# A change to a kernel

A Trainium2 kernel in raw Bass. Each change is traced through the code before it is run; then its result is given, and at the end why.

## The inputs

From the reference program:

~~~python
kernel_name = 'mk_flamingo_gated_d1_seqx_r4_1cbab5'
~~~

The reference program's inputs, by name, type and shape:

~~~text
x: float32 [2, 1024, 256]
ctx_1024: float32 [2, 64, 256]
g_xattn: float32 [1]
g_ffn: float32 [1]
L0_xattn_Wq: float32 [256, 1024]
L0_xattn_Wk: float32 [256, 1024]
L0_xattn_Wv: float32 [256, 1024]
L0_xattn_Wo: float32 [1024, 256]
L0_xattn_bo: float32 [256]
L0_ffn_gate_w: float32 [256, 8]
L0_ffn_w1: float32 [8, 256, 1024]
L0_ffn_b1: float32 [8, 1024]
L0_ffn_w2: float32 [8, 1024, 256]
L0_ffn_b2: float32 [8, 256]
~~~

## The kernel

This version passes the check below. Parts that the changes do not touch are left out, as marked.

~~~python
import concourse.bass as bass
from concourse import mybir
from contextlib import ExitStack
def gated_cross_attention_moe_kernel(nc, x, xT, ctx_tokens, g_xattn, g_ffn, Wq, Wk, Wv, Wo, bo,
                                     gate_w, w1, b1, w2, b2, out):
    f32 = mybir.dt.float32
    f32r = mybir.dt.float32r
    u32 = mybir.dt.uint32
    i32 = mybir.dt.int32
    ALU = mybir.AluOpType
    ACT = mybir.ActivationFunctionType
    AX = mybir.AxisListType.X
    ds = bass.ds
    P = 128
    B, M, D = ctx_tokens.shape
    S = out.shape[0] // B
# ... lines 17 to 22 left out
    TB = S // P
    KD = D // P
    NP = HD // P
    NF = F // P
    HM = H * M
    CH = 512
    NCH = S // CH
    BANK = 512
    NQ = B * TOP
# ... lines 32 to 35 left out
    def x_block(b, t0, t1):
        first = next(n for n, (part, u0, u1) in enumerate(_X_BLOCKS) if part == b and u0 <= t0 and t1 <= u1)
# ... lines 38 to 40 left out
    out_rows = out.rearrange("(b p t) d -> p b t d", b=B, t=TB)
    cursor = [(nc.sbuf_base + 63) // 64 * 64]
    def place(name, shape, dtype=f32, at=None):
        size = 4
        for n in shape[1:]:
            size *= n
        offset = cursor[0] if at is None else at[0]
        t = nc.alloc_sbuf_tensor_at(name, shape, dtype, offset=offset)
        (cursor if at is None else at)[0] = offset + (size + 31) // 32 * 32
        return t
# ... lines 51 to 59 left out
    ve_p = place("ve_p", [P, TB])
    nu_p = place("nu_p", [P, TB])
    ve_x = place("ve_x", [P, NT])
    ve_y = place("ve_y", [P, NT])
    dm = place("dm", [P, TB])
    nu = place("nu", [P, TB])
# ... lines 66 to 91 left out
    bo_rows = place("bo_rows", [M, D])
    warm_w = place("warm_w", [P, P])
    warm = place("warm", [1, 2])
    b2_rows = place("b2_rows", [E, D])
    mixT = place("mixT", [E, P])
    cursor[0] = (cursor[0] + 63) // 64 * 64
    first = [cursor[0]]
    wk_sb = place("wk_sb", [P, KD, HD], at=first)
    wv_sb = place("wv_sb", [P, KD, HD], at=first)
    wo_sb = place("wo_sb", [P, NP, D], at=first)
    wqT = place("wqT", [P, NP, D], at=first)
    kT_sb = place("kT_sb", [P, NP, B, M], at=first)
    vT_sb = place("vT_sb", [P, NP, B, M], at=first)
    ctx_sb = place("ctx_sb", [P, D], at=first)
    ctxT = place("ctxT", [P, KD, P], at=first)
    XT0, XT1 = 6, 14
    raw_home = [cursor[0]]
    xs = [place("xs0", [P, XT1 - XT0, KD, P], at=raw_home)]
    spread = [place("spread0", [P, 2, P, TB - XT0], at=raw_home)]
    assert raw_home[0] <= cursor[0] + 2 * KD * HD * 4
    spread_home = [cursor[0] + 3 * KD * HD * 4]
    spread.append(place("spread1", [P, 2, P, NT - TB], at=spread_home))
    assert spread_home[0] <= cursor[0] + 4 * KD * HD * 4
    first2 = [cursor[0]]
    stage_w1 = [place("stage_w1_0", [P, KD, F], at=first2)]
    stage_w2 = [place("stage_w2_0", [P, NF, D], at=first2)]
    w1_hi = place("w1_hi", [P, KD, F], f32r, at=first2)
    w1_lo = place("w1_lo", [P, KD, F], f32r, at=first2)
    w2_hi = [place("w2_hi_0", [P, NF, D], f32r, at=first2)]
    w2_lo = [place("w2_lo_0", [P, NF, D], f32r, at=first2)]
    w1_home = first2[0] - 4 * KD * F * 4
    first3 = [first2[0]]
    traw_home = [first2[0]]
    oT = place("oT", [P, KD, S], at=first2)
    yb = place("yb", [P, 2, D], at=first3)
    xs.append(place("xs1", [P, NT - XT1, KD, P], at=first3))
    assert first3[0] <= first2[0]
    HF = F // 2
# ... lines 130 to 136 stand in the diff
    a_hi = place("a_hi", [P, KD, B * HM], f32r, at=second)
    a_lo = place("a_lo", [P, KD, B * HM], f32r, at=second)
    vw = place("vw", [P, B * NP, 2 * D], f32r, at=second)
    sx_home = [second[0]]
    sx = place("sx", [P, 2, HM], at=second)
    third = [second[0]]
    pT_hi = place("pT_hi", [P, 2, NP, P], f32r, at=second)
    pT_lo = place("pT_lo", [P, 2, NP, P], f32r, at=second)
    xT_hi = place("xT_hi", [P, 2, KD, P], f32r, at=second)
    xT_lo = place("xT_lo", [P, 2, KD, P], f32r, at=second)
    xn = place("xn", [P, 2, D], at=second)
    yT_home = second[0]
    yT_hi = place("yT_hi", [P, KD, NT * P], f32r, at=second)
    yT_lo = place("yT_lo", [P, KD, NT * P], f32r, at=second)
    t_hi = place("t_hi", [P, 4, CH], f32r, at=second)
    t_lo = place("t_lo", [P, 4, CH], f32r, at=second)
    late_home = [second2[0]]
    stage_w1.append(place("stage_w1_1", [P, KD, F], at=second2))
    stage_w2.append(place("stage_w2_1", [P, NF, D], at=second2))
    wx_lo = [place("wx_lo_0", [P, NB, HF], f32r, at=late_home)]
    snap_late = place("snap_2", [P, CH], at=late_home)
    assert late_home[0] <= second2[0]
    wx_hi.append(place("wx_hi_1", [P, NB, HF], f32r, at=second2))
    snap.append(place("snap_1", [P, CH], at=second2))
    w2_hi.append(place("w2_hi_1", [P, NF, D], f32r, at=second2))
    w2_lo.append(place("w2_lo_1", [P, NF, D], f32r, at=second2))
    h_hi = place("h_hi", [P, 4, CH], f32r, at=second2)
    traw = [place("traw_0", [P, 4, CH], at=second2), place("traw_1", [P, 4, CH], at=traw_home)]
    assert second2[0] <= sx_home[0]
    gel = place("gel", [P, 4, CH], at=sx_home)
    assert sx_home[0] <= third[0]
    h_lo = place("h_lo", [P, 4, CH], f32r, at=third)
    wx_lo.append(place("wx_lo_1", [P, NB, HF], f32r, at=third))
    assert third[0] <= yT_home
    snap.append(snap_late)
    def as_f32(ap):
        return ap.bitcast(f32)
    stack = ExitStack()
    with stack:
        ps = stack.enter_context(nc.psum_tensor("ps", [P, 8, BANK], f32))
# ... lines 177 to 185 left out
        mixT_done, mixT_ready, b2_done, b2_added = (sem(n) for n in ("mixT_done", "mixT_ready", "b2_done", "b2_added"))
# ... lines 187 to 212 left out
        h_done, gelu_done, hhi_ready, hlo_ready, w2_done = (
            sem(n) for n in ("h_done", "gelu_done", "hhi_ready", "hlo_ready", "w2_done"))
        prod_done, snap_done, csum_done = (sem(n) for n in ("prod_done", "snap_done", "csum_done"))
        sum_ready, wx_hi_done, wx_lo_done = (sem(n) for n in ("sum_ready", "wx_hi_done", "wx_lo_done"))
        w2x_hi_done, w2x_lo_done, hhi_by_act = (sem(n) for n in ("w2x_hi_done", "w2x_lo_done", "hhi_by_act"))
        t_raw, t_hi_done, t_lo_done = (sem(n) for n in ("t_raw", "t_hi_done", "t_lo_done"))
        FREE_BANKS, FREE_GELS, FREE_SPLITS = 2, 4, 4
# ... lines 220 to 229 left out
        UNITS = NF // 2
        LAST = (NQ - 1) * UNITS - 1
        N0 = NCH * NF
        TURN, FINAL = UNITS, 2 * UNITS
        ALPHA, BETA, DELTA, SPARE = 4, 5, 6, 7
        A11, A12, A22, S1, S2, S3, S4 = range(NB)
        T1, T3, T2, T4 = range(4)
        C11, C22, C12, C21 = range(4)
        WX_ORDER = [A22, A11, A12, S1, S3, S2, S4]
# ... lines 239 to 247 left out
        def columns(b, col):
            return ds((b * NCH + chunk_of(b, col)) * CH, CH)
        def part_of(i):
            return {C11: (0, 0), C22: (1, 1), C12: (0, 1), C21: (1, 0)}[i]
# ... lines 252 to 254 left out
        def h_of(g, i):
            return N0 + 4 * g + i
        def products(g, k):
            return NB * g + k
# ... lines 259 to 262 left out
        def raw_block(w, blk):
            k, half = {A11: (0, 0), A12: (1, 0), A22: (1, 1), S1: (1, 1), S3: (0, 1), S2: (0, 0), S4: (1, 0)}[blk]
            return w[:, k, half * HF:(half + 1) * HF]
        T_END = NT - CH // P
        TILE_HOME = [(2, 0), (2, D), (3, 0), (SPARE, 0)]
        def tile_acc(j):
            bank, c0 = TILE_HOME[j]
            return ps[:, bank, c0:c0 + D]
        def back_bank(pair):
            return (DELTA, BETA, DELTA, BETA, BETA, DELTA)[pair]
        def sum_is_through(eng, b, c):
            if b == 0:
                eng.wait_ge(w2_done, FREE_SPLITS + h_of(TURN - 1, (C21, C12)[c]) + 1)
            else:
                eng.wait_ge(w2_done, FREE_SPLITS + h_of(LAST, 0) + 2)
                eng.wait_ge(oTT_done, TB // 2)
        oT0_ready, oT1_ready, oTT_done, x2_done, stored = (
            sem(n) for n in ("oT0_ready", "oT1_ready", "oTT_done", "x2_done", "stored"))
# ... lines 281 to 286 left out
        GRP_BANK = dict(zip(groups, [0, 1, 2, 3, 4, 5, 6, 0, 1, 2, 3, 4, 6, 4, 5, 0, 6] + [0, 1] * len(LATE)))
# ... lines 288 to 309 left out
        X_PARTS = [(0, TB // 2), (TB // 2, TB), (TB, NT)]
        X_BY_DVE = X_PARTS[1][0]
        SPREAD_PARTS = [(XT0, TB), (TB, NT)]
# ... lines 313 to 321 left out
        def wait_pos(eng, s, v):
            if v > 0:
                eng.wait_ge(s, v)
        block = stack.enter_context(nc.Block())
        @block.sync
        def _(sp):
            def load_x(i, b, t0, t1):
                sp.dma_start(xt[:, b * TB + t0:b * TB + t1, :], x_block(b, t0, t1)).then_inc(ld_x[i], 16)
# ... lines 330 to 332 left out
            load_x(1, 0, 2, TB // 2)
# ... lines 334 to 339 left out
            load_x(2, 0, TB // 2, TB)
            sp.dma_start(wo_sb[:, :, :], Wo.rearrange("(k p) n -> p k n", p=P)).then_inc(ld_wo, 16)
            sp.dma_start(bo_rows[:, :], bo.rearrange("(o n) -> o n", o=1).broadcast_to([M, D])).then_inc(ld_bo, 16)
            load_x(3, 1, 0, TB)
# ... lines 344 to 359 left out
            for q in range(NQ):
# ... lines 361 to 363 left out
                elif q == TOP:
# ... lines 365 to 378 left out
                if q == NQ - 1:
                    sp.wait_ge(w2x_lo_done, counted(q, 0, 2))
                sp.dma_start(stage_w2[stage][:, :, :],
                             w2[ds(e, 1), :, :].rearrange("o (k p) n -> p (o k) n", p=P)).then_inc(staged_w2[stage], 16)
            for i in range(T_END // 2):
                b, t = i * 2 // TB, i * 2 % TB
                sp.wait_ge(x2_done, i + 1)
                sp.dma_start(out_rows[:, b, t:t + 2, :], xt[:, i * 2:i * 2 + 2, :]).then_inc(stored, 16)
            sp.wait_ge(tile_ready, 1)
            sp.dma_start(out_rows[:, B - 1, T_END - TB:T_END - TB + 2, :], xt[:, T_END:T_END + 2, :]).then_inc(stored, 16)
            for t in range(T_END + 2, NT):
                sp.wait_ge(tile_ready, t - T_END)
                sp.dma_start(out_rows[:, B - 1, t - TB:t - TB + 1, :], xt[:, t:t + 1, :]).then_inc(stored, 16)
            sp.wait_ge(stored, 16 * (NT // 2 + 1))
        @block.gpsimd
        def _(pool):
# ... lines 395 to 462 left out
            for t in range(TB, NT):
# ... lines 464 to 468 left out
                pool.wait_ge(xc_ready, NT + t - TB)
# ... lines 470 to 472 left out
        def _(act):
# ... lines 474 to 476 left out
            def y_high(t, bank, c0, until):
                act.wait_ge(yT_done, until)
                for k in range(KD):
                    last = nc.scalar.activation(yT_hi[:, k, t * P:(t + 1) * P],
                                                ps[:, bank, c0 + k * P:c0 + (k + 1) * P],
                                                ACT.Copy, accum_out=ysum[:, k, t:t + 1])
# ... lines 483 to 486 left out
            def w1_high(half):
                cols = slice(half * F // 2, (half + 1) * F // 2)
                act.wait_ge(staged_half[half], 16)
                nc.scalar.activation(w1_hi[:, :, cols], stage_w1[0][:, :, cols], ACT.Copy).then_inc(w_hi_done, 1)
            def w2_high(half):
# ... lines 492 to 494 left out
                nc.scalar.activation(w2_hi[0][:, rows, :], stage_w2[0][:, rows, :], ACT.Copy,
# ... lines 496 to 500 left out
            def group(kind, i):
                n = number[(kind, i)]
                bank = ps[:, GRP_BANK[(kind, i)], :]
                if kind in ("kT", "vT"):
                    act.wait_ge(grp_done, n + 1)
                    dst = kT_sb if kind == "kT" else vT_sb
                    nc.scalar.activation(dst[:, 4 * i:4 * i + 4, :, :].rearrange("p m b j -> p (m b j)"), bank, ACT.Copy,
                                         scale=SCALE if kind == "kT" else 1.0).then_inc(grp_act, 1)
                if kind == "A":
                    act.wait_ge(grp_done, n + 1)
                    nc.scalar.activation(a_part(a_hi, i), bank.rearrange("p (m b x) -> p m b x", m=4, b=B),
                                         ACT.Copy).then_inc(grp_hi, 1)
                if kind == "VW":
# ... lines 514 to 518 left out
                    nc.scalar.activation(vw[:, 2 * i:2 * i + 2, 0:D], bank.rearrange("p (m n) -> p m n", m=2),
                                         ACT.Copy, scale=tg[:, 0:1]).then_inc(grp_hi, 1)
            def x_high(t):
# ... lines 522 to 526 left out
                src = ps[:, 7, 0:D].rearrange("p (k i) -> p k i", k=KD) if t < XT0 else x_raw(t)
                nc.scalar.activation(xT_hi[:, t % 2, :, :], src, ACT.Copy).then_inc(xhi_ready, 1)
# ... lines 529 to 551 left out
            def step(s, par):
                t = s - 2
                if active(t):
                    for half in range(2):
# ... lines 556 to 558 left out
                        nc.scalar.activation(pT_hi[:, par, 4 * half:4 * half + 4, :],
                                             ps[:, 4 + half, :].rearrange("p (m i) -> p m i", m=4),
                                             ACT.Copy).then_inc(phi_ready, 1)
# ... lines 562 to 592 left out
            def finish(b, c):
# ... lines 594 to 596 left out
                nc.scalar.activation(oT[:, 0, c * CH:(c + 1) * CH], ps[:, 2 * c, :], ACT.Identity,
                                     bias=b2sel[:, b, 0:1]).then_inc(oT0_ready, 1)
            act.sem_inc(gelu_done, FREE_BANKS)
            def y_high_1(t):
                y_high(t, 6 + t % 2, 0, t + 1)
            def high(n):
                act.wait_ge(gelu_done, n + 1 + FREE_BANKS)
                act.wait_ge(w2_done, n + 1)
                nc.scalar.activation(h_hi[:, n % 4, :], gel[:, n % 4, :], ACT.Copy).then_inc(hhi_by_act, 1)
            def block_high(q, i):
# ... lines 607 to 610 left out
                if q == NQ - 1:
                    act.wait_ge(prod_done, products(TURN, 0))
                nc.scalar.activation(wx_hi[slot][:, blk, :], raw_block(stage_w1[stage], blk),
                                     ACT.Copy).then_inc(wx_hi_done, 1)
            def rows_high(q, part):
                slot, stage, rows = q % TOP, stage_of(q), slice((1 - part) * UNITS, (2 - part) * UNITS)
                act.wait_ge(staged_w2[stage], 16 if q == 1 else 16 * q)
                act.wait_ge(w2_done, FREE_SPLITS + NCH * NF * (q - 1))
                nc.scalar.activation(w2_hi[slot][:, rows, :], stage_w2[stage][:, rows, :], ACT.Copy,
                                     scale=swt[:, q:q + 1]).then_inc(w2x_hi_done, 1)
            def differences_high(b, i):
                n = T_ORDER[i]
                act.wait_ge(t_raw, 8 * b + T_STEP[n])
                if b > 0:
                    act.wait_ge(prod_done, products(TURN - 1, {T2: 3, T1: 4, T3: 5, T4: 7}[n]))
                nc.scalar.activation(t_hi[:, n, :], traw[b][:, n, :], ACT.Copy).then_inc(t_hi_done, 1)
            def along_expert_0(n):
                if n in Y_AT:
                    y_high_1(Y_AT[n])
                if n == SHARES_AT:
                    route(1)
                if n == 8:
                    rows_high(1, 0)
                if n == 9:
                    block_high(1, RAW)
                if n == 10:
                    block_high(1, RAW + 1)
                if n == 11:
                    block_high(1, RAW + 2)
                    block_high(1, RAW + 3)
                if n in (12, 13):
                    differences_high(0, 2 * (n - 12))
                    differences_high(0, 2 * (n - 12) + 1)
                if n == 14:
                    rows_high(1, 1)
            for n in range(N0):
                act.wait_ge(h_done, n + 1)
                act.wait_ge(hlo_ready, n + 1)
                h_bank = EARLY_BANK[n] if n < 3 else 4 + n % 2
                nc.scalar.activation(gel[:, n % 4, :], ps[:, h_bank, :], ACT.Gelu,
                                     bias=b1sel[:, 0, 0, n % NF:n % NF + 1]).then_inc(gelu_done, 1)
                if n == 0:
                    w2_high(1)
                    act.wait_ge(out_done, NT)
                high(n)
                along_expert_0(n)
                if n == NF - 1:
                    for f in BETWEEN:
                        if f in Y_BETWEEN:
                            y_high_1(Y_BETWEEN[f])
                        if f - BETWEEN[0] < RAW:
                            block_high(1, f - BETWEEN[0])
            act.wait_ge(sel_ready, B)
# ... lines 664 to 678 stand in the diff
                                     scale=1.0 if i in (C11, C12) else -1.0).then_inc(gelu_done, 1)
            def unit(g):
                q, by_act = expert_of(g), g < FINAL
                snapshot(g, 0, ALPHA)
                if g == 0:
                    block_high(q + 1, 0)
                    block_high(q + 1, 1)
                if g == 1:
                    rows_high(q + 1, 0)
                if g == 2:
                    block_high(q + 1, RAW + 2)
                    block_high(q + 1, RAW + 3)
                if g == TURN + 1:
                    block_high(q + 1, 0)
                    block_high(q + 1, 1)
                if g == TURN + 2:
                    rows_high(q + 1, 0)
                if g == TURN + 3:
                    block_high(q + 1, RAW + 2)
                    block_high(q + 1, RAW + 3)
                gelu(g, C11)
                snapshot(g, 1, ALPHA)
                if by_act:
                    high(h_of(g, C11))
                snapshot(g, 2, DELTA)
                if g == 0:
                    block_high(q + 1, 2)
                if g == 1:
                    block_high(q + 1, RAW)
                    block_high(q + 1, RAW + 1)
                if g == 2:
                    rows_high(q + 1, 1)
                if g == TURN - 1:
                    differences_high(1, 0)
                    differences_high(1, 1)
                if g == TURN:
                    finish(0, 1)
                if g == TURN + 1:
# ... lines 717 to 722 left out
                gelu(g, C22)
                if by_act:
                    high(h_of(g, C22))
                gelu(g, C12)
# ... lines 727 to 731 left out
                if by_act:
                    high(h_of(g, C12))
                    high(h_of(g, C21))
                if g == TURN - 1:
                    differences_high(1, 3)
            for g in range(LAST + 1):
# ... lines 738 to 740 left out
        def _(dve):
# ... lines 742 to 746 left out
            def norm(t0, t1, mean, rstd, var, parts=range(4)):
# ... lines 748 to 761 left out
                for part in (1, 2, 3):
                    if part in parts:
# ... lines 764 to 779 left out
            def group(kind, i):
                n = number[(kind, i)]
                bank = ps[:, GRP_BANK[(kind, i)], :]
                if kind == "ctxT":
                    dve.wait_ge(grp_done, n + 1)
                    nc.vector.tensor_copy(ctxT[:, :, :], bank[:, 0:D].rearrange("p (k i) -> p k i", k=KD)).then_inc(grp_dve, 1)
                if kind == "vT":
                    dve.wait_ge(grp_done, n + 1)
                    nc.vector.tensor_copy(vT_sb[:, 4 * i:4 * i + 4, :, :].rearrange("p m b j -> p (m b j)"),
                                          bank).then_inc(grp_dve, 1)
                if kind == "A":
                    dve.wait_ge(grp_hi, HI_AT[(kind, i)])
                    nc.vector.tensor_tensor(a_part(a_lo, i), bank.rearrange("p (m b x) -> p m b x", m=4, b=B),
                                            as_f32(a_part(a_hi, i)), ALU.subtract).then_inc(grp_dve, 1)
                if kind == "VW":
                    dve.wait_ge(tg_ready, 1)
                    dve.wait_ge(grp_hi, HI_AT[(kind, i)])
                    nc.vector.scalar_tensor_tensor(vw[:, 2 * i:2 * i + 2, D:2 * D],
                                                   bank.rearrange("p (m n) -> p m n", m=2), tg[:, 0:1],
# ... lines 799 to 805 left out
            def x_low(t):
                q = t % 2
                src = ps[:, 7, 0:D].rearrange("p (k i) -> p k i", k=KD)
                dve.wait_ge(xhi_ready, t + 1)
                nc.vector.tensor_tensor(xT_lo[:, q, :, :], src, as_f32(xT_hi[:, q, :, :]),
# ... lines 811 to 815 left out
            x_stats(1, range(2, TB // 2))
# ... lines 817 to 826 left out
            x_stats(2, range(TB // 2, TB))
            def step(s, par):
# ... lines 829 to 866 left out
                if active(t) and t >= 2:
                    q = (par + 1) % 2
                    dve.wait_ge(xhi_ready, t + 1)
                    src = ps[:, 7, 0:D].rearrange("p (k i) -> p k i", k=KD) if t < XT0 else x_raw(t)
                    nc.vector.tensor_tensor(xT_lo[:, q, :, :], src, as_f32(xT_hi[:, q, :, :]),
# ... lines 872 to 900 left out
                if s in (2, 3):
                    x_stats(3, range(TB + 4 * (s - 2), TB + 4 * (s - 2) + 4))
# ... lines 903 to 940 left out
            def y_low(t, bank, c0, until):
                dve.wait_ge(yhi_ready, until)
                nc.vector.tensor_tensor(yT_lo[:, :, t * P:(t + 1) * P],
                                        ps[:, bank, c0:c0 + D].rearrange("p (k i) -> p k i", k=KD),
                                        as_f32(yT_hi[:, :, t * P:(t + 1) * P]), ALU.subtract).then_inc(ylo_ready, 1)
            def route_means(b):
                link(nc.vector.tensor_reduce(rep[:, :], ysum[:, :, b * TB:(b + 1) * TB], AX, ALU.add))
# ... lines 948 to 998 left out
            def block_sum(q, i):
                blk = WX_ORDER[RAW + i]
                nxt = stage_w1[stage_of(q)]
                other, spent = {S1: (S3, A22), S3: (S2, None), S2: (S1, A11), S4: (S2, A12)}[blk]
                if spent is not None:
                    dve.wait_ge(wx_lo_done, counted(q, WX_ORDER.index(spent) + 1, NB))
# ... lines 1005 to 1008 left out
            def block_low(q, i):
                blk, slot = WX_ORDER[i], q % TOP
                dve.wait_ge(wx_hi_done, counted(q, i + 1, NB))
                if q == TOP and i == 0:
                    dve.wait_ge(wx_lo_done, NB)
                    dve.wait_ge(w2x_lo_done, 2)
                nc.vector.tensor_tensor(wx_lo[slot][:, blk, :], raw_block(stage_w1[stage_of(q)], blk),
                                        as_f32(wx_hi[slot][:, blk, :]), ALU.subtract).then_inc(wx_lo_done, 1)
            def rows_low(q, part):
                slot, rows = q % TOP, slice((1 - part) * UNITS, (2 - part) * UNITS)
                dve.wait_ge(w2x_hi_done, counted(q, part + 1, 2))
                nc.vector.scalar_tensor_tensor(w2_lo[slot][:, rows, :], stage_w2[stage_of(q)][:, rows, :],
                                               swt[:, q:q + 1], as_f32(w2_hi[slot][:, rows, :]), ALU.mult,
                                               ALU.subtract).then_inc(w2x_lo_done, 1)
# ... lines 1023 to 1026 left out
            def differences(b, i):
                t1, t2, t3, t4 = (traw[b][:, n, :] for n in (T1, T2, T3, T4))
                if i == 0:
                    dve.wait_ge(ylo_ready, (b + 1) * TB)
# ... lines 1031 to 1057 left out
            def split(n):
                dve.wait_ge(gelu_done, n + 1 + FREE_BANKS)
                dve.wait_ge(w2_done, n + 1)
                nc.vector.tensor_copy(h_hi[:, n % 4, :], gel[:, n % 4, :]).then_inc(hhi_ready, 1)
                dve.wait_ge(hhi_ready, n + 1 - h_of(FINAL, 0))
                nc.vector.tensor_tensor(h_lo[:, n % 4, :], gel[:, n % 4, :], as_f32(h_hi[:, n % 4, :]),
                                        ALU.subtract).then_inc(hlo_ready, 1)
            def remainder(g, i):
                if g < FINAL:
                    low(h_of(g, i))
                else:
                    split(h_of(g, i))
# ... lines 1070 to 1106 left out
                if n == 14:
                    block_low(1, RAW + 3)
                    differences_low(0, 1)
                    differences_low(0, 2)
                if n == 15:
                    rows_low(1, 0)
                    rows_low(1, 1)
            def second_residual(pair):
                tiles = xt[:, 2 * pair:2 * pair + 2, :]
                dve.wait_ge(oTT_done, pair + 1)
                nc.vector.tensor_tensor(tiles, ps[:, back_bank(pair), :].rearrange("p (t d) -> p t d", t=2), tiles,
                                        ALU.add).then_inc(x2_done, 1)
            def b2_mix():
                dve.wait_ge(mixT_done, 1)
                nc.vector.tensor_copy(mixT[:, :], ps[0:E, DELTA, 0:P]).then_inc(mixT_ready, 1)
            def b2_row():
                dve.wait_ge(b2_done, 1)
                tiles = xt[:, T_END:NT, :]
                row = ps[:, BETA, 0:D].unsqueeze(1).broadcast_to([P, NT - T_END, D])
                nc.vector.tensor_tensor(tiles, row, tiles, ALU.add).then_inc(b2_added, 1)
            def finish(b, c):
                sum_is_through(dve, b, c)
                if b == 0 and c == NCH - 1:
                    dve.wait_ge(t_lo_done, 4 * B)
                nc.vector.tensor_scalar(oT[:, 1, c * CH:(c + 1) * CH], ps[:, 2 * c + 1, :], b2sel[:, b, 1:2],
                                        None, ALU.add).then_inc(oT1_ready, 1)
            for n in range(N0):
                low(n)
                along_expert_0(n)
                if n == NF - 1:
                    for f in BETWEEN:
                        if f in Y_BETWEEN:
                            y_low_1(Y_BETWEEN[f])
                        if f - BETWEEN[0] < RAW:
                            block_low(1, f - BETWEEN[0])
                        if f == BETWEEN[1]:
                            differences(0, 4)
                        if f == BETWEEN[3]:
# ... lines 1145 to 1151 stand in the diff
                                        ALU.add).then_inc(csum_done, 1)
            def unit(g):
                q = expert_of(g)
                if g > 0:
                    remainder(g - 1, C21)
                if g == TURN:
# ... lines 1158 to 1164 stand in the diff
                    differences(1, 0)
                if g == 1:
                    block_sum(q + 1, 0)
                    block_sum(q + 1, 1)
                    block_low(q + 1, 2)
                if g == 2:
                    block_low(q + 1, RAW)
                    block_low(q + 1, RAW + 1)
                    differences(1, 5)
                if g == TURN - 1:
                    block_low(q + 1, RAW + 3)
                    rows_low(q + 1, 0)
                if g == TURN:
                    differences_low(1, 3)
                    rows_low(q, 1)
                if g == TURN + 1:
                    block_low(q + 1, 0)
                    block_low(q + 1, 1)
                if g == TURN + 2:
                    block_sum(q + 1, 1)
                    block_sum(q + 1, 2)
                if g == TURN + 3:
                    block_low(q + 1, RAW)
                    block_low(q + 1, RAW + 1)
                    rows_low(q + 1, 0)
                if g == FINAL:
                    b2_mix()
                    rows_low(q, 1)
                if g in (FINAL + 1, FINAL + 2):
                    second_residual(2 * (g - FINAL - 1))
                remainder(g, C11)
                if g == 1:
                    differences(1, 3)
                if g == TURN - 1:
# ... lines 1199 to 1210 stand in the diff
                    differences(1, 1)
                    differences(1, 2)
                if g == 1:
                    block_sum(q + 1, 2)
                    block_sum(q + 1, 3)
                    differences(1, 4)
                if g == 2:
                    block_low(q + 1, RAW + 2)
                    differences(1, 6)
                    differences(1, 7)
                if g == TURN - 1:
                    differences_low(1, 1)
                if g == TURN:
                    finish(0, 0)
                if g == TURN + 1:
                    block_low(q + 1, 2)
                    block_sum(q + 1, 0)
                if g == TURN + 2:
                    block_sum(q + 1, 3)
                if g == TURN + 3:
                    block_low(q + 1, RAW + 2)
                remainder(g, C12)
            for g in range(LAST + 1):
                unit(g)
            remainder(LAST, C21)
            finish(B - 1, 0)
            for pair in (TB // 2, TB // 2 + 1):
                second_residual(pair)
            dve.wait_ge(b2_added, 1)
            dve.wait_ge(tile_done, 1)
            pair = xt[:, T_END:T_END + 2, :]
            nc.vector.tensor_tensor(pair, ps[:, TILE_HOME[0][0], :].rearrange("p (t d) -> p t d", t=2), pair,
                                    ALU.add).then_inc(tile_ready, 1)
            for t in range(T_END + 2, NT):
                dve.wait_ge(tile_done, t - T_END)
                nc.vector.tensor_tensor(xt[:, t, :], tile_acc(t - T_END), xt[:, t, :], ALU.add).then_inc(tile_ready, 1)
        @block.tensor
        def _(pe):
# ... lines 1249 to 1257 left out
            def group(kind, i):
                bank = ps[:, GRP_BANK[(kind, i)], :]
                if GRP_BEFORE[(kind, i)]:
                    wait_group_read(pe, *GRP_BEFORE[(kind, i)])
                if kind == "ctxT":
                    pe.wait_ge(ident_ready, 1)
                    pe.wait_ge(ld_ctx, 16)
                    for k in range(KD):
                        last = nc.tensor.transpose(bank[:, k * P:(k + 1) * P], ctx_sb[:, k * P:(k + 1) * P], ident[:, :])
                if kind in ("kT", "vT"):
# ... lines 1268 to 1270 left out
                    for m in range(4):
                        for k in range(KD):
                            c0 = (4 * i + m) * P
                            last = mm(bank[:, m * P:(m + 1) * P], w_sb[:, k, c0:c0 + P], ctxT[:, k, :],
# ... lines 1275 to 1319 left out
            def step(s, par):
# ... lines 1321 to 1364 left out
                if active(t):
# ... lines 1366 to 1377 left out
                    boff = (t // TB) * HM
# ... lines 1379 to 1396 left out
                if active(t):
                    if t % TB == 0:
                        wait_group_read(pe, "VW", 4 * (t // TB) + 3)
                    wait_pos(pe, x1_done, t - 1)
                    bm = (t // TB) * NP
# ... lines 1402 to 1405 left out
                        if m == 3 and s in Y_AFTER:
                            pe.wait_ge(ylo_ready, Y_AFTER[s])
                            y_transpose(Y_AFTER[s], 7, D)
                        vh, vl = (vw[:, ds(bm + m, 1), c * D:(c + 1) * D].rearrange("p o n -> p (o n)") for c in range(2))
                        last = three(acc, pT_hi[:, par, m, :], pT_lo[:, par, m, :], vh, vl, m == 0, m == NP - 1)
                    last.then_inc(out_done, 1)
            def y_transpose(t, bank, c0):
                pe.wait_ge(y_ready, t + 1)
                for k in range(KD):
                    last = nc.tensor.transpose(ps[:, bank, c0 + k * P:c0 + (k + 1) * P],
                                               yb[:, t % 2, k * P:(k + 1) * P], ident[:, :])
                last.then_inc(yT_done, 1)
            def route(b):
                pe.wait_ge(rep_ready, b + 1)
                pe.wait_ge(ylo_ready, (b + 1) * TB)
                pe.wait_ge(ld_gate, 16)
                for k in range(KD):
                    last = mm(ps[:, LOGITS[b], D:D + E], repb[:, k, :], gate_sb[:, k, :], start=(k == 0), stop=(k == KD - 1))
                last.then_inc(logits_done, 1)
            def first_layer(c, f):
                n, tok = c * NF + f, c * CH
                h_bank = EARLY_BANK[f] if n < 3 else 4 + f % 2
                if n >= OWN_BANK:
                    pe.wait_ge(gelu_done, n + 1)
                for k in range(KD):
                    hi, lo = (w[:, k, f * P:(f + 1) * P] for w in (w1_hi, w1_lo))
                    last = three(ps[:, h_bank, :], hi, lo, yT_hi[:, k, ds(tok, CH)], yT_lo[:, k, ds(tok, CH)],
                                 k == 0, k == KD - 1)
                last.then_inc(h_done, 1)
            run_steps(step)
            pe.wait_ge(plo_ready, 2 * NT)
            pe.sem_inc(w2_done, FREE_SPLITS)
            def token_tile(g, i, j):
                q, f, n = expert_of(g), piece_of(g, i)[0], h_of(g, i)
                first, last = q == TOP and f == 0, (g, i) == (LAST, C21)
                slot, toks, acc = q % TOP, slice(j * P, (j + 1) * P), tile_acc(j)
                hi, lo = h_hi[:, n % 4, toks], h_lo[:, n % 4, toks]
                mm(acc, hi, w2_hi[slot][:, f, :], start=first and j != 1, stop=False, skip_group_check=True)
# ... lines 1444 to 1455 stand in the diff
                    pe.wait_ge(hlo_ready, n + 1 + FREE_GELS)
                hi, lo = (w[:, f, d * P:(d + 1) * P] for w in (w_hi, w_lo))
                last = three(ps[:, c * KD + d, :], hi, lo, h_hi[:, n % 4, :], h_lo[:, n % 4, :], start, stop)
                if d == KD - 1:
                    last.then_inc(w2_done, 1)
            def second_layer(c, f):
                for d in range(KD):
                    second_layer_half(c, f, c * NF + f, d, w2_hi[0], w2_lo[0], f == 0, False)
            def behind_unit(g, part):
                if g == 0:
                    f, c = NF - BEHIND + part // KD, NCH - 1
                    second_layer_half(c, f, c * NF + f, part % KD, w2_hi[0], w2_lo[0], False, False)
                    return
                half_of(g - 1, part // KD, part % KD)
            def half_of(g, i, d):
                (f, c), q, n = piece_of(g, i), expert_of(g), h_of(g, i)
                slot = q % TOP
                if g % UNITS == 0 and i == C11 and d == 0:
                    pe.wait_ge(w2x_lo_done, counted(q, 2, 2))
                if g == TURN and i in (C11, C22) and d == 0:
                    pe.wait_ge(oT0_ready, (C11, C22).index(i) + 1)
                    pe.wait_ge(oT1_ready, (C11, C22).index(i) + 1)
                if q < TOP:
                    second_layer_half(c, f, n, d, w2_hi[slot], w2_lo[slot], False, (g, i) == (TURN - 1, (C21, C12)[c]))
                    return
                if c == 0:
                    second_layer_half(c, f, n, d, w2_hi[slot], w2_lo[slot], q == TOP and f == UNITS, (g, i) == (LAST, C12))
                    return
                if d == 0:
                    pe.wait_ge(hlo_ready, n + 1 + FREE_GELS)
                for j in (2 * d, 2 * d + 1):
                    last = token_tile(g, i, j)
                if d == KD - 1:
                    last.then_inc(w2_done, 1)
            def back(pair):
# ... lines 1491 to 1498 stand in the diff
                                               oT[:, j % KD, t0:t0 + P], ident[:, :])
                last.then_inc(oTT_done, 1)
            def y_transpose_1(t):
                if t == TB:
                    pe.wait_ge(x1_done, NT)
                if t == TB + 1:
                    pe.wait_ge(gelu_done, FREE_BANKS + 3)
                pe.wait_ge(ylo_ready, max(TB, t - 1))
                y_transpose(t, 6 + t % 2, 0)
            for c in range(NCH):
                for f in range(NF):
                    if c == 0:
                        if f < 3:
                            continue
                        if f == NF // 2:
                            pe.wait_ge(w_lo_done, 2)
                    first_layer(c, f)
                    if c * NF + f in Y_AT:
                        y_transpose_1(Y_AT[c * NF + f])
                    if c == 0 and f == BEHIND:
                        pe.wait_ge(w_lo_done, 3)
                    if f >= BEHIND:
                        second_layer(c, f - BEHIND)
                    if c * NF + f == PICK_AT:
                        route(1)
                if c == 0:
                    for f in BETWEEN:
                        if f == NF // 2:
                            pe.wait_ge(w_lo_done, PIECES0)
                        second_layer(c, f)
                        y_transpose_1(Y_BETWEEN[f])
            def weights(g, blk):
                if g % UNITS == 0:
                    pe.wait_ge(wx_lo_done, counted(expert_of(g), WX_ORDER.index(blk) + 1, NB))
                slot, cols = expert_of(g) % TOP, slice(g % UNITS * P, (g % UNITS + 1) * P)
                return wx_hi[slot][:, blk, cols], wx_lo[slot][:, blk, cols]
            def tokens(g, k, col):
                cols = columns(batch_of(g), col)
                return yT_hi[:, k, cols], yT_lo[:, k, cols]
            def differences(g, n):
                if g in (0, TURN):
                    pe.wait_ge(t_lo_done, 4 * batch_of(g) + T_ORDER.index(n) + 1)
                return t_hi[:, n, :], t_lo[:, n, :]
            def product(bank, w, y, start, stop):
                acc = ps[:, bank, :]
                mm(acc, w[0], y[0], start=start, stop=False, skip_group_check=True)
                mm(acc, w[0], y[1], start=False, stop=False, skip_group_check=True)
                mm(acc, w[1], y[0], start=False, stop=stop, skip_group_check=True).then_inc(prod_done, 1)
            def product_1(g):
                pe.wait_ge(gelu_done, FREE_BANKS + h_of(g, 0) - (g == 0))
                if g == TURN:
# ... lines 1550 to 1569 stand in the diff
                    pe.wait_ge(x2_done, 2 * (g - FINAL - 1) + 1)
                product(DELTA, weights(g, S1), differences(g, T1), True, False)
            def product_7(g):
                pe.wait_ge(snap_done, 3 * g + 2)
                product(ALPHA, weights(g, S3), differences(g, T3), False, False)
            def product_3(g):
# ... lines 1576 to 1590 stand in the diff
                behind_unit(g, 5)
                product_7(g)
                behind_unit(g, 6)
                product_3(g)
                behind_unit(g, 7)
                product_4(g)
            def unit(g):
                backs = g - FINAL - 1 if g in (FINAL + 1, FINAL + 2) else None
                behind_unit(g, 0)
                if g in (0, 1, TURN + 1):
                    behind_unit(g, 1)
                product_1(g)
                if g not in (0, 1, TURN + 1):
                    behind_unit(g, 1)
                if backs is not None:
# ... lines 1606 to 1613 stand in the diff
                behind_unit(g, 4)
                if backs is not None:
                    back(2 * backs + 1)
                if g == FINAL:
                    b2_row()
                product_7(g)
                behind_unit(g, 5)
                product_3(g)
                behind_unit(g, 6)
                product_4(g)
                behind_unit(g, 7)
            def last_tiles(g):
                for i in (C22, C12):
                    for d in range(KD):
                        half_of(g, i, d)
                for d in range(KD):
                    half_of(g, C11, d)
                for pair in (TB // 2, TB // 2 + 1):
                    back(pair)
                pe.wait_ge(hlo_ready, h_of(g, C21) + 1 + FREE_GELS)
                for j in range(CH // P):
                    last = token_tile(g, C21, j)
                    if j > 0:
                        last.then_inc(tile_done, 1)
            for g in range(LAST + 1):
                if g == TURN:
                    unit_at_turn(g)
                else:
                    unit(g)
            last_tiles(LAST)
_INS = ["x", "ctx_1024", "g_xattn", "g_ffn", "L0_xattn_Wq", "L0_xattn_Wk", "L0_xattn_Wv", "L0_xattn_Wo",
        "L0_xattn_bo", "L0_ffn_gate_w", "L0_ffn_w1", "L0_ffn_b1", "L0_ffn_w2", "L0_ffn_b2"]
_X_BLOCKS = [(0, 0, 2), (0, 2, 4), (0, 4, 8), (1, 0, 8)]
def _laid_out(a, name):
    import numpy as _np
    if name == "xT":
        b, s, d = a.shape
        a = a.reshape(b, 128, s // 128, d // 128, 128).transpose(4, 0, 2, 3, 1)
        a = a.reshape(128, b * s // 128, d // 128, 128)
# ... lines 1653 to 1682 left out
~~~

## The check

Each version is built for the chip and then run in the instruction-level simulator with its race detector on. The run must end, and the outputs must be finite and agree with the reference within bounds. A version can fail by a data race, a semaphore race, a deadlock, NaN or inf, wrong values, a read of memory that it has not written, or a refusal by the build. The simulator fills memory that was never written with NaN and refuses most reads of bytes that still belong to an earlier tile.

## Change 1, to the kernel above

~~~diff
--- before.py
+++ after.py
@@ -130,7 +130,7 @@
     NB = 7
     wx_home = [w1_home]
     wx_hi = [place("wx_hi_0", [P, NB, HF], f32r, at=wx_home)]
-    snap = [place("snap_0", [P, CH], at=wx_home)]
+    snap = [None]
     assert wx_home[0] <= w1_home + 2 * KD * F * 4
     second = [max(first[0], first2[0])]
     second2 = [second[0]]
@@ -664,15 +664,25 @@
             act.wait_ge(mix_ready, B)
             def snapshot(g, k, bank):
                 act.wait_ge(prod_done, products(g, (1, 3, 4)[k]))
-                nc.scalar.activation(snap[k][:, :], ps[:, bank, :], ACT.Copy).then_inc(snap_done, 1)
+                if k == 0 and g == FINAL + 1:
+                    act.wait_ge(b2_added, 1)
+                if k == 0 and g in (FINAL + 2, FINAL + 3):
+                    act.wait_ge(x2_done, 2 * (g - FINAL - 1))
+                if k == 2 and g == 0:
+                    act.wait_ge(w2x_lo_done, 2)
+                dst = ps[:, BETA, :] if k == 0 else snap[k][:, :]
+                nc.scalar.activation(dst, ps[:, bank, :], ACT.Copy).then_inc(snap_done, 1)
             def gelu(g, i):
                 n, f = h_of(g, i), piece_of(g, i)[0]
                 if i == C21:
                     act.wait_ge(prod_done, products(g, NB))
                     src = ps[:, ALPHA, :]
+                elif i == C11:
+                    act.wait_ge(prod_done, products(g, 2))
+                    src = ps[:, BETA, :]
                 else:
-                    act.wait_ge(csum_done, 3 * g + (C11, C22, C12).index(i) + 1)
-                    src = snap[{C11: 0, C22: 2, C12: 1}[i]][:, :]
+                    act.wait_ge(csum_done, 2 * g + (C22, C12).index(i) + 1)
+                    src = snap[{C22: 2, C12: 1}[i]][:, :]
                 act.wait_ge(hlo_ready, n + 1)
                 nc.scalar.activation(gel[:, n % 4, :], src, ACT.Gelu,
                                      bias=b1sel[:, batch_of(g), expert_of(g) % TOP, f:f + 1],
@@ -1145,7 +1155,7 @@
                             differences(0, 5)
                             block_sum(1, 0)
             def block_total(g, k):
-                bank, part, product = ((BETA, 0, 2), (ALPHA, 2, 5), (DELTA, 1, 6))[k]
+                bank, part, product = ((ALPHA, 2, 5), (DELTA, 1, 6))[k]
                 dve.wait_ge(prod_done, products(g, product))
                 dve.wait_ge(snap_done, 3 * g + part + 1)
                 nc.vector.tensor_tensor(snap[part][:, :], ps[:, bank, :], snap[part][:, :],
@@ -1158,7 +1168,6 @@
                     differences_low(1, 2)
                 if g == FINAL:
                     block_low(q, RAW + 3)
-                block_total(g, 0)
                 if g == 0:
                     differences_low(0, 3)
                     block_low(q + 1, 0)
@@ -1199,12 +1208,12 @@
                     differences_low(1, 0)
                 if g == TURN:
                     finish(0, 1)
-                block_total(g, 1)
+                block_total(g, 0)
                 if g in (FINAL + 1, FINAL + 2):
                     second_residual(2 * (g - FINAL - 1) + 1)
                 if g == FINAL:
                     b2_row()
-                block_total(g, 2)
+                block_total(g, 1)
                 remainder(g, C22)
                 if g == 0:
                     block_low(q + 1, 1)
@@ -1444,12 +1453,12 @@
                 mm(acc, hi, w2_lo[slot][:, f, :], start=False, stop=False, skip_group_check=True)
                 return mm(acc, lo, w2_hi[slot][:, f, :], start=False, stop=last, skip_group_check=True)
             def b2_mix():
-                pe.wait_ge(csum_done, 3 * FINAL)
+                pe.wait_ge(csum_done, 2 * FINAL)
                 nc.tensor.transpose(ps[0:E, DELTA, 0:P], mix[:, TOP, :], ident[:, :]).then_inc(mixT_done, 1)
             def b2_row():
                 pe.wait_ge(ld_b2, 16)
                 pe.wait_ge(mixT_ready, 1)
-                pe.wait_ge(csum_done, 3 * FINAL + 1)
+                pe.wait_ge(gelu_done, FREE_BANKS + h_of(FINAL, C11) + 1)
                 mm(ps[:, BETA, 0:D], mixT[:, :], b2_rows[:, :], start=True, stop=True).then_inc(b2_done, 1)
             def second_layer_half(c, f, n, d, w_hi, w_lo, start, stop):
                 if d == 0:
@@ -1491,8 +1500,11 @@
                 ready = NCH if pair < TB // 2 else NCH + 1
                 pe.wait_ge(oT0_ready, ready)
                 pe.wait_ge(oT1_ready, ready)
-                pe.wait_ge(csum_done, (3 * (FINAL + 1), 3 * (FINAL + 1) + 1, 3 * (FINAL + 2), 3 * (FINAL + 2) + 1,
-                                       3 * LAST + 1, 3 * LAST + 3)[pair])
+                unit_of = FINAL + 1 + pair // 2
+                if back_bank(pair) == BETA:
+                    pe.wait_ge(gelu_done, FREE_BANKS + h_of(unit_of, C11) + 1)
+                else:
+                    pe.wait_ge(csum_done, 2 * (unit_of + (pair >= TB // 2)))
                 for j in range(2 * KD):
                     t0 = (2 * pair + j // KD) * P % S
                     last = nc.tensor.transpose(ps[:, back_bank(pair), j * P:(j + 1) * P],
@@ -1550,20 +1562,13 @@
                     pe.wait_ge(ylo_ready, NT)
                 product(ALPHA, weights(g, A11), tokens(g, 0, 0), True, False)
             def product_2(g):
-                if g == 0:
-                    pe.wait_ge(gelu_done, FREE_BANKS + N0)
-                else:
-                    pe.wait_ge(csum_done, 3 * (g - 1) + 1)
-                if g == FINAL + 1:
-                    pe.wait_ge(b2_added, 1)
-                if g in (FINAL + 2, FINAL + 3):
-                    pe.wait_ge(x2_done, 2 * (g - FINAL - 1))
-                product(BETA, weights(g, A12), tokens(g, 1, 0), True, True)
+                pe.wait_ge(snap_done, 3 * g + 1)
+                product(BETA, weights(g, A12), tokens(g, 1, 0), False, True)
             def product_6(g):
                 pe.wait_ge(snap_done, 3 * g + 1)
                 product(ALPHA, weights(g, S2), differences(g, T2), False, False)
             def product_5(g):
-                wait_pos(pe, csum_done, 3 * g)
+                wait_pos(pe, csum_done, 2 * g)
                 if g == FINAL:
                     pe.wait_ge(mixT_ready, 1)
                 if g in (FINAL + 1, FINAL + 2):
@@ -1576,15 +1581,15 @@
                 pe.wait_ge(snap_done, 3 * g + 3)
                 product(DELTA, weights(g, S4), tokens(g, 1, 1), False, True)
             def product_4(g):
-                pe.wait_ge(csum_done, 3 * g + 2)
+                pe.wait_ge(csum_done, 2 * g + 1)
                 product(ALPHA, weights(g, A22), differences(g, T4), False, True)
             def unit_at_turn(g):
                 behind_unit(g, 0)
                 behind_unit(g, 1)
                 product_1(g)
                 behind_unit(g, 2)
+                behind_unit(g, 3)
                 product_2(g)
-                behind_unit(g, 3)
                 product_6(g)
                 behind_unit(g, 4)
                 product_5(g)
@@ -1606,8 +1611,8 @@
                     back(2 * backs)
                 if g == FINAL:
                     b2_mix()
+                behind_unit(g, 2)
                 product_2(g)
-                behind_unit(g, 2)
                 product_6(g)
                 behind_unit(g, 3)
                 product_5(g)
~~~

### Trace

1. The diff, hunk by hunk.
- Placement: `snap_0` is dropped and `snap = [None]`, so wx_home shrinks.
- ACT `snapshot`: k=0 now writes `ps[:, BETA, :]`. There are new waits on b2_added (g=FINAL+1), x2_done (FINAL+2, FINAL+3) and w2x_lo_done (k=2, g=0).
- ACT `gelu`: C11 reads BETA after prod_done products(g,2). C22 and C12 use csum_done `2 * g + ...`.
- DVE `block_total`: two entries, ALPHA and DELTA. The call for BETA is gone, the others are renumbered.
- PE `b2_mix`, `b2_row`, `back`: waits rewritten to 2 per unit, or to gelu_done for BETA.
- PE `product_2`: waits on snap_done and start becomes False. Its gelu_done, csum_done, b2_added and x2_done waits go.
- PE `product_5`, `product_4`: counts 2g and 2g+1.
- PE order: in both units product_2 moves behind one more `behind_unit`.

2. Constants. `"p (t d) -> p t d", t=2` over a 512-column bank gives D=256 and KD=2. The `n == 15` branch of along_expert_0 and NCH=2 fit N0=16, NF=8, UNITS=4. So TURN=4, FINAL=8 and, with NQ=4, LAST=11. ALPHA=4, BETA=5, DELTA=6. FREE_BANKS=2.

3. Placement. `snap[0]` is used nowhere: `dst` picks BETA for k=0, the gelu dict names only 2 and 1, and block_total uses parts 2 and 1. The list still appends snap_1 and then snap_late, so indices 1 and 2 keep their buffers. Space only shrinks.

4. Is the ACT write to PSUM legal? It is fp32, 512 columns, in one bank, from another PSUM bank. The Trainium skill's PSUM page allows ScalarE 4-byte writes there. Legal.

5. First write of BETA, g=0. The last user of bank 5 is n=15 (`4 + n % 2`). product_1 waits only 2+16-1=17, that is gelu n=14. Can snapshot(0,0) write while gelu 15 reads bank 5? ACT runs `high(15)` in between, which waits gelu_done >= 15+1+2=18, so gelu 15 is complete. On PE, h_done for n=15 was awaited before that gelu. Ordered.

6. BETA for g=1 and later. snapshot(g,0) waits prod_done 7g+1. product_1(g) waited gelu_done 2+h_of(g,0), so all four gelus of unit g-1 are done, the BETA read among them. product_2(g) waits snap_done 3g+1, and gelu C11 waits prod_done 7g+2. No bank-5 overlap in the plain units.

7. csum counts. Each unit now raises it twice. C22: 2g+1 after ALPHA+snap_2; C12: 2g+2 after DELTA+snap_1. product_4 needs ALPHA read by block_total 0: 2g+1. product_5 needs DELTA free: 2g. `b2_mix` at 2*8=16 means all of unit 7. back: pair 0 gives 2*9=18, pair 2 gives 2*10=20, pair 5 gives 2*(11+1)=24, which is every total. All match.

8. Waits that left product_2. b2_added now stands on snapshot(9,0); x2_done 2 and 4 on snapshot(10,0) and (11,0). product_2 follows those through snap_done. back(1), back(3) and back(4) into BETA wait gelu_done of C11 in units 9, 10 and 11. That covers the last read of BETA. At g=8 b2_row on PE waits gelu_done 2+h_of(8,C11)+1, likewise. No conflict.

9. Can these waits close a cycle? At g=8 gelu C11 needs product_2 and hlo_ready, both before b2_row in their queues' order. DVE b2_row comes after block_total 0 and needs b2_done. PE gives it before product_7. snapshot(9,0) then gets b2_added. snapshot(10,0) needs x2_done 2: DVE second_residual(1) needs back(1), which needs gelu(9,C11), an earlier entry on ACT. snapshot(0,2) needs w2x_lo_done 2, from rows_low at n=15, before unit 0 on DVE. No cycle in the printed lines.

10. Now the value in BETA. The matmul is `product(BETA, ..., False, True)`: it must add A12's product onto what ACT wrote. The Trainium skill's PSUM page says ScalarE writes leave has_written alone, and a matmul without first_mm adds where the bit is set but overwrites where it is clear. Which bits are set in bank 5?
- g=0: first_layer n=15 wrote all 512 columns with its start at k=0 and more matmuls after, so all bits are set. (Where `LOGITS[1]` lies is left out, but n=15's start matmul is after `PICK_AT` or resets the bank itself.)
- g=0 to 8: product_2 never clears, so bits stay set and the sum is M1+M2. Correct in a middle trip such as g=5.

11. g=8, after product_2: `mm(ps[:, BETA, 0:D], mixT[:, :], b2_rows[:, :], start=True, stop=True)`. The output is 128 partitions by 256 columns. Start clears the bits of the whole 2 KiB bank on all four quadrants and sets only columns 0:256. Columns 256:512 are clear.

12. Does anything set them again before product_2(9)? In unit(9) PE order is behind_unit(0), product_1 (ALPHA), behind_unit(1), back(0) in `back_bank(0)`=DELTA, behind_unit(2), product_2. behind_unit writes banks 0 to 3, or tile homes in 2, 3 and 7. None is bank 5. back(1), which does write BETA, comes after behind_unit(4). So nothing does.

13. Result at g=9. ACT writes M1 in 512 columns. The first matmul of product_2 adds in columns 0:256 and overwrites M1 in 256:512; the next two add there. gelu(9,C11) thus sees M2 alone for 256 tokens of 512. Before the change `snap[0]` was added by DVE, so bits did not matter. The lost term is a full half of the D contraction for that hidden block, finite and large.

14. Units 10 and 11: back(1) and back(3) put four transposes of 128 columns into BETA. If each carries a start, only the last 128 columns stay set; the transpose's default flag is not printed. That may enlarge the error but is not needed for it.

15. Other start=False products: ALPHA opens with product_1 start True, DELTA with product_5 start True, both 512 wide, with no start in those banks before their later products. b2_mix and back(0) in DELTA precede product_5. Intact.

16. Forecast: orderings and counts hold on the printed lines. The certain fault on every schedule is the cleared half of bank 5 at g=FINAL+1, giving finite, wrong hidden values and wrong output for batch 1. Nothing raises an error earlier, since product passes skip_group_check=True.

Verdict before the run: it gives wrong values (chance of passing: 5 in 100).

### Result

The version passed the check.

## Why change 1 passed

A near version failed with a data race:

~~~text
RaceCondition: Single-core race (core 0)
WRITE(snap_2_131) without proper synchronization with prior op READ(stage_w2_1_129) which is DVE instruction #361, but this WRITE is only synchronized with DVE instructions through #358.
[cut]
~~~

From that version to this one:

~~~diff
--- before.py
+++ after.py
@@ -669,4 +669,6 @@
                 if k == 0 and g in (FINAL + 2, FINAL + 3):
                     act.wait_ge(x2_done, 2 * (g - FINAL - 1))
+                if k == 2 and g == 0:
+                    act.wait_ge(w2x_lo_done, 2)
                 dst = ps[:, BETA, :] if k == 0 else snap[k][:, :]
                 nc.scalar.activation(dst, ps[:, bank, :], ACT.Copy).then_inc(snap_done, 1)
~~~

The easiest place to break is `snap_2`. It is placed at `late_home` behind `wx_lo_0`. With D=256 and F=1024, `wx_lo_0` takes 14336 bytes, and `snap_2` takes the next 2048, which are the last 2048 bytes of `stage_w2_1`, its rows 6 and 7. At n=15 DVE runs `rows_low(1, 0)` and `rows_low(1, 1)`, which read `stage_w2`; in unit 0 ACT writes `snap[2]`. Before the change, `gelu(0, C11)` waited for `csum_done` 1. That came from `block_total(g, 0)`, queued on DVE behind both `rows_low` calls, and the gelu precedes `snapshot(g, 2, DELTA)` on ACT. The change removes that call, and C11 now waits for `prod_done` 2. The remaining `hlo_ready` wait of 17 includes the initial 4 implied by `FREE_GELS`, so it reaches only n=12.

`act.wait_ge(w2x_lo_done, 2)` restores the order, one count per `rows_low`. The near version lacks only this wait and its `if`, and its message names the pair: a write of `snap_2` against a DVE read of `stage_w2_1`, #361, with order only through #358. That #361 is one of the `rows_low` reads is likely.

Why BETA's values pass is less certain. By the skill's PSUM page, ACT writes leave has_written alone, so columns 256:512 at g=9 should lose the first product. The simulator may count an ACT write as written, it may clear fewer bits than the whole bank at the start of `b2_row`, or the error may fit the bounds; no run shown separates these. The chip result is not run.

The trace in hindsight. Step 16 called the fault "certain on every schedule". Steps 11 to 13 apply the chip's bit rule correctly: `b2_row` starts on `ps[:, BETA, 0:D]` only, and `product_2` uses `False, True`. The unchecked assumptions were that the simulator treats an ACT write and the bank-wide clear the same way and that the lost term exceeds the bounds. The printed code offered a reason to lower confidence: `snapshot` deliberately puts the first addend into BETA by ACT in every unit. It did not decide the simulator's rule, and the pass does not refute the concern for the chip.

Step 3, "Space only shrinks", checked names and not aliases. Step 9 used `w2x_lo_done` 2 only to look for a cycle and never asked what it protects. The line `snap_late = place("snap_2", [P, CH], at=late_home)`, with the removed `block_total(g, 0)` before `gelu(g, C11)`, would have shown the lost order and its replacement. Steps 5 to 8 recount correctly.

To carry over. When a removed instruction also carried a semaphore increment, list what its queue position ordered, aliased staging buffers included, and find the wait that replaces it. Where an engine write seeds a PSUM accumulation, keep the chip's bit rule apart from what a simulator pass shows.
